# A change to a kernel

A Trainium2 kernel in raw Bass. Each change is traced through the code before it is run; then its result is given, and at the end why.

## The inputs

From the reference program:

~~~python
kernel_name = 'mk_adaln_ffn_d2_seqx_r4_0a4ad8'
~~~

The reference program's inputs, by name, type and shape:

~~~text
x: float32 [32, 64, 1024]
itok_B_0_15: int32 [32]
itok_B_2_6: int32 [32]
L0_cond_weights: float32 [16, 64, 64]
L0_ffn_W_base: float32 [1024, 1024]
L0_ffn_b_base: float32 [1024]
L0_ffn_enc0: float32 [32, 1024]
L0_ffn_enc1: float32 [8, 1024]
L0_ffn_coefs0: float32 [3, 1024, 32]
L0_ffn_coefs1: float32 [3, 1024, 8]
L0_ffn_mask0: bool [3, 1024, 32]
L0_ffn_mask1: bool [3, 1024, 8]
L1_cond_W_gate: float32 [2752, 1024]
L1_cond_W_up: float32 [2752, 1024]
L1_cond_W_down: float32 [1024, 2752]
L1_cond_A_gate: float32 [1, 16, 16, 1024]
L1_cond_B_gate: float32 [1, 16, 2752, 16]
L1_cond_A_up: float32 [1, 16, 16, 1024]
L1_cond_B_up: float32 [1, 16, 2752, 16]
L1_cond_A_down: float32 [1, 16, 16, 2752]
L1_cond_B_down: float32 [1, 16, 1024, 16]
L1_ffn_weight: float32 [1024, 1024]
L1_ffn_bias: float32 [1024]
~~~

## The kernel

This version passes the check below. Parts that the changes do not touch are left out, as marked.

~~~python
from contextlib import ExitStack
import concourse.bass as bass
from concourse import mybir
F32 = mybir.dt.float32
F32R = mybir.dt.float32r
U8 = mybir.dt.uint8
ALU = mybir.AluOpType
ACT = mybir.ActivationFunctionType
P = 128
H = 1024
KC = H // P
F = 2752
PT = 3
# ... lines 14 to 17 left out
G = 512
S = 64
NB = 32
NG = NB * S // G
# ... lines 22 to 25 left out
STACK = 3 * RL
# ... lines 27 to 31 left out
SPLIT_X, SPLIT_W, SPLIT_REM, SPLIT_GU, SPLIT_BD = 0, 4, 12, 13, 55
# ... lines 33 to 50 left out
START = 1
CONSTS = 4
S1_BANKS = ((0, 2), (2, 4), (4, 6))
OUT_BANKS = (0, 1, 2, 6, 7, 3, 4, 5)
X1_BANKS = {True: (6, 7, 0, 1, 0, 1, 2, 0), False: (6, 7, 0, 1, 2, 3, 0, 1)}
BESIDE = {0: ("B", 0), 1: ("B", 1), 2: ("B", 2), 3: ("AG", 0), 4: ("AU", 1), 5: ("REM", None), 6: ("G0", None)}
WEIGHT_BANKS = 2
# ... lines 58 to 66 left out
def build_layers(nc, x, cond_index, lora_index, cond_w, W_base, b_base, enc0, enc1, coefs, masks, fourier, scratch,
                 W_gate, W_up, W_down, A_gate, B_gate, A_up, B_up, A_down, B_down, sign_w, bias, identity,
                 own_batch, out):
    with ExitStack() as ctx:
        def sb(name, shape, dtype):
            return ctx.enter_context(nc.sbuf_tensor(name, shape, dtype))
        def sem(name):
            return ctx.enter_context(nc.semaphore(name))
        with ExitStack() as early:
            def early_sb(name, shape, dtype=F32):
                return early.enter_context(nc.sbuf_tensor(name, shape, dtype))[:]
# ... lines 78 to 88 left out
        with ExitStack() as late:
            late.enter_context(nc.sbuf_tensor("below_out", [P, 2 * KC * G + 7168], F32))
            out_sb = late.enter_context(nc.sbuf_tensor("out_sb", [P, G // 32, P], F32))
        x1 = sb("x1", [P, 2, KC, G], F32R)
        hidden = sb("hidden", [P, 9216], F32R)
# ... lines 94 to 100 stand in the diff
        split = sb("split", [P, SPLIT_SLOTS, 2, H], F32R)
        lora_b_rem = sb("lora_b_rem", [P, 3, 2, P], F32R)
        mix = sb("mix", [P, 2, 3, P], F32R)
        mixed = turned[:].rearrange("p (s k t) -> p s k t", s=2, k=KC)
        signs = turned[:].rearrange("p (m o) -> p m o", m=KC)
# ... lines 106 to 111 left out
        nat = sb("nat", [P, NAT_SLOTS, H], F32)
        nat_a = sb("nat_a", [P, 2, 4, 256], F32)
        nat_b = sb("nat_b", [P, 2, 4, 2, PT * RANK], F32)
        nat_b_rem = sb("nat_b_rem", [P, 2, 2, 2, RANK], F32)
        nat_ad = sb("nat_ad", [P, 4, 96], F32)
        nat_c = sb("nat_c", [P, 4, P], F32)
        acc = sb("acc", [P, 10, G], F32)
        gated = sb("gated", [P, G], F32)
        act_f = sb("act_f", [P, G], F32)
        own_sb = sb("own_sb", [P, GB + 4], F32)
        b_col = sb("b_col", [P, KC], F32)
        bias_col = sb("bias_col", [P, KC], F32)
        out_halves = [out_sb[:], nat_down[:].rearrange("p a b -> p (a b)")[:, 0:G // 32 * P]
                      .rearrange("p (n c) -> p n c", c=P)]
        ps = ctx.enter_context(nc.psum_tensor("ps", [P, 8, 512], F32))
        ident_in, const_in, const_set = sem("ident_in"), sem("const_in"), sem("const_set")
        coef_in, enc_in = sem("coef_in"), sem("enc_in")
        table_in = [sem(f"table_in{i}") for i in range(4)]
        base_in = [sem(f"base_in{i}") for i in range(BASE_SLOTS)]
        kept_step, wsum_done, g_psum, g_read = sem("kept_step"), sem("wsum_done"), sem("g_psum"), sem("g_read")
        base_turned, w_psum, w_added = sem("base_turned"), sem("w_psum"), sem("w_added")
        w_stored = [sem(f"w_stored{u}") for u in range(KC)]
        nat_full = [sem(f"nat_full{i}") for i in range(NAT_SLOTS)]
        nat_c_full = [sem(f"nat_c_full{p}") for p in range(4)]
        nat_down_full, nat_b_full = sem("nat_down_full"), sem("nat_b_full")
        nat_a_full = [sem("nat_a_full0"), sem("nat_a_full1")]
        nat_b_rem_full, nat_ad_full, nat_sign_full = sem("nat_b_rem_full"), sem("nat_ad_full"), sem("nat_sign_full")
        pool_passed = sem("pool_passed")
        plain_hi, plain_lo = sem("plain_hi"), sem("plain_lo")
        piece_turned, piece_hi, piece_lo = sem("piece_turned"), sem("piece_hi"), sem("piece_lo")
        mix_hi, mix_lo = sem("mix_hi"), sem("mix_lo")
        mixed_psum, mixed_hi, mixed_lo = sem("mixed_psum"), sem("mixed_hi"), sem("mixed_lo")
# ... lines 144 to 150 stand in the diff
        gate_psum, up_psum = sem("gate_psum"), sem("up_psum")
        gate_read, up_read = sem("gate_read"), sem("up_read")
# ... lines 153 to 158 stand in the diff
        block = ctx.enter_context(nc.Block())
        def nat_slot(g, n):
            return (NAT_UNITS * g + n) % NAT_SLOTS
        def nat_filled(g, q, n):
            return (PART_UNITS // NAT_SLOTS * q + (NAT_UNITS * g + n) // NAT_SLOTS + 1) * 128
        def is_last(q):
            return isinstance(q, int) and q == NQ - 1
        def piece_number(g, q, c):
# ... lines 167 to 172 stand in the diff
                for dst, src in ((b_col, b_base), (bias_col, bias)):
                    for hq in range(4):
                        with nc.allow_non_contiguous_dma(reason="1024 words, once"):
                            sp.dma_start(dst[32 * hq:32 * hq + 32, :], src.rearrange("(q k h) -> q h k", q=4, k=KC)[hq])\
                              .then_inc(const_in, 16)
            base_rows = W_base.rearrange("(oq u oo) (hq c) -> u hq oo oq c", oq=4, u=KC, hq=4)
            def load_base(u):
                if u >= BASE_SLOTS:
                    sp.wait_ge(base_turned, u - BASE_SLOTS + 1)
                for hq in range(4):
                    sp.dma_start(base[32 * hq:32 * hq + 32, u % BASE_SLOTS], base_rows[u, hq])\
                      .then_inc(base_in[u % BASE_SLOTS], 16)
            x_rows = x.rearrange("(n p) c -> n p c", p=P)
            part_rows = [a[0:FB, :].rearrange("(q fq ff j) (hq c) -> q ff fq j hq c", q=NQ, fq=4, j=PT, hq=4)
                         for a in (W_gate, W_up)]
            rest_rows = [a[FB:F, :].rearrange("(fq ff) (hq c) -> hq ff fq c", fq=2, hq=4) for a in (W_gate, W_up)]
            sign_rows = sign_w.rearrange("(b u o) (hq c) -> u hq o b c", u=KC, b=4, hq=4)
# ... lines 190 to 194 left out
            def free_nat(g, q, n):
                if n >= NAT_GU + 3:
                    name = ("nextG0", "nextU0", "nextG1", "U1", "G2", "U2")[n - NAT_GU - 3]
                    if n >= NAT_GU + 6:
                        sp.wait_ge(piece_turned, piece_number(g, q, first_of(name) + 2))
                    elif isinstance(q, int) and q == 0:
                        sp.wait_ge(piece_turned, piece_number(g, 0, first_of(name.removeprefix("next")) + 2))
                    else:
                        sp.wait_ge(piece_turned, piece_number(g, q - 1, first_of(name) + 2))
                elif n >= 3:
                    kind, what = before[n]
                    if kind == "plain":
                        sp.wait_ge(plain_lo, 12 * g + what + 1)
                    else:
                        sp.wait_ge(piece_turned, piece_number(g, 0, first_of(what) + 2))
            def nat_quadrant(g, hq, n):
                return nat[32 * hq:32 * hq + 32, nat_slot(g, n), :].rearrange("p (b c) -> p b c", b=4)
            def load_gate_up(g, q, n, part, k):
                free_nat(g, q, n)
                for hq in range(4):
                    src = part_rows[k % 2][bass.ds(part, 1), :, :, k // 2, hq, :].rearrange("a f b c -> (a f) b c")
                    sp.dma_start(nat_quadrant(g, hq, n), src).then_inc(nat_full[nat_slot(g, n)], 32)
            def load_down(part):
                for fq in range(4):
                    sp.dma_start(nat_down[32 * fq:32 * fq + 32],
                                 down_rows[bass.ds(part, 1), fq].rearrange("a h b c -> (a h) b c"))\
                      .then_inc(nat_down_full, 16)
            def load_sign_part(g, q):
                if not isinstance(q, int):
                    sp.wait_ge(piece_turned, piece_number(g, q - 1, first_of("Sq") + 2))
                elif q == 0:
                    sp.wait_ge(piece_turned, piece_number(g, 0, first_of("AU") + 2))
                else:
                    before_last = (NQ - 2, "Sq") if q == 6 else (NQ - 1, "S6")
                    sp.wait_ge(piece_turned, piece_number(g, before_last[0], first_of(before_last[1]) + 2))
                for hq in range(4):
# ... lines 231 to 237 stand in the diff
                    free_nat(g, 0, n)
                elif ahead is not None:
                    sp.wait_ge(piece_turned, piece_number(ahead, NQ - 1, first_of(("U1", "G2", "U2")[p]) + 2))
                sp.dma_start(nat[:, nat_slot(g, n), :], x_rows[4 * g + p]).then_inc(nat_full[nat_slot(g, n)], 128)
            def load_weight(g, u):
                n = NAT_W + u
# ... lines 244 to 255 stand in the diff
                    sp.dma_start(nat_down[32 * quadrant:32 * quadrant + 32, :, 0:32], down_rest[quadrant % 2])\
                      .then_inc(nat_down_full, 16)
            def load_part(g, q):
# ... lines 259 to 263 left out
                sp.wait_ge(piece_turned, piece_number(g, q, first_of("D2") + 2))
                load_down(q + 1)
                load_gate_up(g, q, NAT_GU + PART_UNITS + 2, q + 1, 2)
            def group(g):
                free_nat(g, 0, NAT_REM)
                for t in range(2):
                    for hq in range(4):
                        sp.dma_start(nat_quadrant(g, hq, NAT_REM)[:, 2 * t:2 * t + 2, :], rest_rows[t][hq])\
# ... lines 272 to 274 left out
                sp.wait_ge(out_stored[1], 64 * (START + g))
# ... lines 276 to 278 left out
                with sp.Fori(1, NQ - 1) as q:
# ... lines 280 to 285 left out
            sp.dma_start(act_f[:, 0:P], identity).then_inc(ident_in, 16)
            sp.dma_start(own_sb[:], own_batch).then_inc(ident_in, 16)
            for p in range(3):
                load_x(0, p)
            for i in range(2):
                sp.dma_start(coef[i], coefs[i].rearrange("e (p c) r -> p e (c r)", c=KC)).then_inc(coef_in, 16)
                sp.dma_start(coef_mask[i], masks[i].rearrange("e (p c) r -> p e (c r)", c=KC)).then_inc(coef_in, 16)
            load_x(0, 3)
            for n in range(3):
                sp.dma_start(enc[R0 * n:R0 * n + R0, :], enc0).then_inc(enc_in, 16)
                sp.dma_start(enc[3 * R0 + R1 * n:3 * R0 + R1 * n + R1, :], enc1).then_inc(enc_in, 16)
            table_rows = fourier.rearrange("(p c) n -> p c n", c=KC)
            for i in range(4):
                sp.dma_start(table[:, 2 * i:2 * i + 2], table_rows[:, 2 * i:2 * i + 2]).then_inc(table_in[i], 16)
            for u in range(BASE_SLOTS):
                load_base(u)
            for semaphore in out_stored:
                sp.sem_inc(semaphore, 64 * START)
# ... lines 304 to 306 left out
            sp.wait_ge(plain_lo, 4)
            for slot in range(NAT_SLOTS):
                sp.sem_inc(nat_full[slot], 128 * sum(nat_slot(0, n) == slot for n in range(NAT_W, NAT_W + KC)))
            for g in range(NG - 1):
# ... lines 311 to 313 left out
                load_x(g + 1, 3, g)
                load_weight(g + 1, 0)
                load_weight(g + 1, 1)
                store(g)
# ... lines 318 to 326 stand in the diff
                      for a in (B_gate, B_up)]
            b_rest = [a[0, :, FB:F, :].rearrange("a (fq ff) r -> a ff fq r", fq=2) for a in (B_gate, B_up)]
            ad_rows = A_down[0, :, :, 0:FB].rearrange("a r (q fq c) -> q a fq r c", q=NQ, fq=4)
            ad_last = A_down[0, :, :, FB:F].rearrange("a r (fq c) -> a fq r c", fq=2)
# ... lines 331 to 341 left out
            def load_a(index, a, slot):
                for b, i in enumerate(index):
                    pool.dma_start(nat_a[b % 2::2, slot, b // 2, :],
                                   a[0, bass.ds(i, 1)].rearrange("a r (hq c) -> hq (a r) c", hq=4))\
# ... lines 346 to 375 left out
            def group(g):
                index = chosen(lora_index, g)
                wait(piece_lo, START + LOW_PIECES * g)
                load_a(index, A_gate, 0)
                wait(piece_turned, PIECES * g)
                load_a(index, A_up, 1)
                load_b(index, 0)
# ... lines 383 to 389 stand in the diff
                load_ad(index, 0)
                with pool.Fori(0, NQ - 1) as q:
                    wait_turned(g, q - 1, "nextB", 3)
                    load_b(index, q + 1)
# ... lines 394 to 399 left out
            for g in range(NG - 1):
# ... lines 401 to 405 left out
            group(NG - 1)
        HALVES = ((slice(0, P // 2), slice(0, G // 2)), (slice(P // 2, P), slice(G // 2, G)))
        def rest_columns(kind):
            return lora_b_rem[:, kind].rearrange("p t (n f) -> p (t n) f", n=2)[:, 0::3, :]
        def rank_bank_pair(j):
            return ps[:, RANK_BANKS + j, 0:256].rearrange("p (s t) -> p s t", s=2)
        def rank_bank(row, word):
            return ps[row:row + 64, RANK_BANKS:RANK_BANKS + 4, P * word:P * word + P]
        def bank_of(c):
            return ps[:, T_BANK + c % 2, :]
        def down(s, m):
            return down_later[:, s, m - 1, :] if m else down_first[:, s, :]
# ... lines 418 to 422 left out
        def sign_target(u, half):
            return signs[:, 4 * half:4 * half + 4, bass.ds(P * u, P)]
        @block.scalar
        def _(act):
            def copy(dst, src):
                return act.activation(dst, src, ACT.Copy)
# ... lines 429 to 440 left out
            def plain_unit(g, i, n, m):
                act.wait_ge(nat_full[nat_slot(g, n)], nat_filled(g, 0, n))
                slot_read(g, 0, m)
                copy(*tiled(i, split[:, m % SPLIT_SLOTS, 0, :], nat[:, nat_slot(g, n), :])).then_inc(plain_hi, 1)
# ... lines 445 to 458 left out
            def sign_unit(g, q, name, u):
                c = first_of(name)
                for half in range(2):
                    piece(g, q, c + half, sign_target(u, half),
                          bank_of(c + half).rearrange("p (m o) -> p m o", m=4), ACT.Sign)
            def down_tile(g, q, j):
                c = first_of(f"D{j}")
                act.wait_ge(down_psum, START + DOWNS * g + STAGE * q)
                for half in range(2):
                    piece(g, q, c + half, down_w[:, 0, j, 4 * half:4 * half + 4, :],
                          bank_of(c + half).rearrange("p (m h) -> p m h", m=4))
            def lora_b_tiles(g, q, name, part, js=range(PT)):
                c = first_of(name)
                act.wait_ge(up_psum, START + TILES * g + PT * part)
                for j in js:
                    doubled(g, q, c + j, [lora_b[:, kind, j].rearrange("p t f -> p (t f)") for kind in range(2)],
                            bank_of(c + j)[:, 0:256])
            def cond(g, p):
                act.wait_ge(nat_c_full[p], 32 * (g + 1))
                act.wait_ge(mixed_psum, START + 8 * g + max(0, 2 * p - 2))
                copy(mix[:, p % 2, 0, :], nat_c[:, p, :]).then_inc(mix_hi, 1)
            def mixing(g, e):
                p, kh = e // 2, e % 2
                b0, b1 = S1_BANKS[e % 3]
                src = ps[:, b0:b1, :].rearrange("p a (k n t) -> p (a k) n t", k=2, n=2)
                act.wait_ge(mixed_psum, START + 8 * g + e + 1)
                copy(acc[:, 4 * kh:4 * kh + 4, P * p:P * p + P], src[:, :, 1, :]).then_inc(xt_copied, 1)
                copy(mixed[:, 0, 4 * kh:4 * kh + 4, P * p:P * p + P], src[:, :, 0, :]).then_inc(mixed_hi, 1)
            def x1_tile(g, u):
                act.wait_ge(x1_sum, 8 * g + u + 1)
                copy(x1[:, 0, u, :], acc[:, u, :]).then_inc(x1_hi, 1)
            def adapter_unit(g, name, n):
                c = first_of(name)
                for half in range(2):
                    piece(g, 0, c + half, pairs[:, 4 * half:4 * half + 4, :, n, :],
                          bank_of(c + half).rearrange("p (k j r) -> p k j r", k=4, j=4))
            def ranks(g):
                act.wait_ge(rank_psum, g + 1)
                act.wait_ge(out_sum, START + 8 * g)
# ... lines 498 to 504 stand in the diff
                        tokens = slice(P * j, P * j + P)
                        last = copy(lora_t[32 * j:32 * j + 32, n, :, tokens],
                                    act_f[32 * n:32 * n + 32, tokens].unsqueeze(1).to_broadcast([32, 2, P]))
                last.then_inc(rank_hi, 2)
            def down_ranks(g):
                act.wait_ge(ranks_added, g + 1)
                for (rows, tokens), (other, _) in zip(HALVES, HALVES[::-1]):
                    last = copy(gated[rows, tokens], act_f[other, tokens])
                last.then_inc(ranks_moved, 1)
                act.wait_ge(rank_sum, 3 * g + 3)
                for rows, tokens in HALVES:
                    last = copy(rest_in[rows, 0, tokens], act_f[rows, tokens])
                last.then_inc(rank_hi, 1)
            def act_rest(g):
                act.wait_ge(up_read, START + ACTS * g)
                act.wait_ge(rest_psum, g + 1)
                for (_, tokens), (other, _) in zip(HALVES, HALVES[::-1]):
                    last = act.activation(gated[other, tokens], ps[0:64, 2, tokens], ACT.Silu)
                last.then_inc(gate_read, 1)
                act.wait_ge(rank_lo, START + 3 * g + 2)
                copy(act_f[0:64, 256:512], ps[64:128, 2, 256:512]).then_inc(rest_moved, 1)
                act.wait_ge(up_read, START + ACTS * g + 1)
                for (_, tokens), (other, _) in zip(HALVES, HALVES[::-1]):
                    last = copy(rest_in[other, 0, tokens], act_f[other, tokens])
                last.then_inc(act_hi, 1)
            def act_tile(g, q, j):
                act.wait_ge(up_read, START + ACTS * g + PT * q + j + 1)
                act.wait_ge(gate_psum, TILES * g + PT * q + j + 1)
                act.activation(gated[:], ps[:, 2 * j % 3, :], ACT.Silu).then_inc(gate_read, 1)
                act.wait_ge(up_read, START + ACTS * g + PT * q + j + 2)
                copy(acts[:, 0, j, :], act_f[:]).then_inc(act_hi, 1)
            def last_weights(g, q, name, slot_of):
                c = first_of(name)
                for half in range(2):
                    cols = slice(512 * half, 512 * half + 512)
# ... lines 540 to 576 left out
            def made_unit(u):
                slot_read(0, 0, SPLIT_W + u)
                act.wait_ge(w_added, u + 1)
                copy(split[:, (SPLIT_W + u) % SPLIT_SLOTS, 0, :], base_t[:, u]).then_inc(plain_hi, 1)
# ... lines 581 to 593 left out
            def first_layer_all(g, making):
                act.wait_ge(out_psum, START + 8 * g)
                for u in range(KC):
# ... lines 597 to 607 left out
                    elif n is not None:
# ... lines 609 to 613 left out
                    elif name is not None:
# ... lines 615 to 620 left out
                doubled(g, 0, c, [rest_columns(kind) for kind in range(2)],
                        bank_of(c)[:, 0:P].rearrange("p (t f) -> p t f", t=2))
            def group(g, last):
                act.wait_ge(x1_psum, 8 * g + KC)
                act.wait_ge(out_stored[0], 64 * (START + g))
                ranks(g)
                unit(g, 0, "U0", SPLIT_GU + 1)
                unit(g, 0, "G1", SPLIT_GU + 2)
# ... lines 629 to 635 stand in the diff
                    part(g, q, False)
                part(g, NQ - 1, True)
                down_ranks(g)
                sign_unit(g, NQ - 1, "S7", 7)
                for m in range(KC):
                    if m == 1:
                        act.wait_ge(down_psum, START + DOWNS * (g + 1))
                    act.wait_ge(down_added, ADDED + DOWNS * (g + 1) - KC + m + 1)
                    copy(down(0, m), acc[:, m, :]).then_inc(down_hi, 1)
                if not last:
# ... lines 646 to 651 stand in the diff
            mixing_all(0, False)
            for u in range(3):
                made_unit(u)
                store_weight(u)
            store_weight(3)
            first_layer_all(0, True)
            for g in range(NG - 1):
                group(g, False)
            group(NG - 1, True)
        @block.vector
        def _(dve):
            def lo(dst, full, hi):
                return dve.tensor_tensor(dst, full, hi.bitcast(F32), ALU.subtract)
            def plain_unit(g, i, n, m):
                s = m % SPLIT_SLOTS
                dve.wait_ge(plain_hi, 12 * g + i + 1)
                lo(*tiled(i, split[:, s, 1, :], nat[:, nat_slot(g, n), :], split[:, s, 0, :])).then_inc(plain_lo, 1)
# ... lines 669 to 675 left out
            def piece_low(g, q, c, dst, src, hi):
                dve.wait_ge(piece_hi, piece_number(g, q, c) + 1)
                lo(dst, src, hi).then_inc(piece_lo, 1)
            def doubled_low(g, q, c, kinds, src):
                dve.wait_ge(piece_hi, piece_number(g, q, c) + 1)
                for kind, (rows, _) in enumerate(HALVES):
                    last = lo(kinds[2][rows], src[rows], kinds[kind][rows])
                last.then_inc(piece_lo, 1)
            def turn_unit(g, q, c, rows):
                for half in range(2):
                    turn(g, q, c + half, bank_of(c + half).rearrange("p (k b h) -> p k b h", k=4, b=4),
# ... lines 687 to 716 left out
            def b_down_unit(g, q):
                dve.wait_ge(nat_a_full[0], 128 * (2 * g + 2))
                c = first_of("BD")
                rows = nat_a[:, 0].rearrange("p a c -> p (a c)").rearrange("p (q m s r) -> p m q r s", q=4, m=KC, s=2)
                for half in range(2):
# ... lines 722 to 724 left out
                    for m4 in range(4):
                        for hq in range(4):
                            t = dve.transpose(bank_of(c + half)[:, P * m4 + 32 * hq:P * m4 + 32 * hq + 32],
                                              rows[:, 4 * half + m4, hq])
# ... lines 729 to 733 left out
            def down_tile(g, q, j):
                c = first_of(f"D{j}")
                dve.wait_ge(nat_down_full, 64 * (8 * g + q + 1))
                rows = nat_down[:].rearrange("p (q m) (f j) -> p m q f j", q=4, j=PT)
                for half in range(2):
                    turn(g, q, c + half, bank_of(c + half).rearrange("p (m q h) -> p m q h", m=4, q=4),
                         rows[:, 4 * half:4 * half + 4, :, :, j])
                for half in range(2):
                    ms = slice(4 * half, 4 * half + 4)
                    piece_low(g, q, c + half, down_w[:, 1, j, ms, :], bank_of(c + half).rearrange("p (m h) -> p m h", m=4),
                              down_w[:, 0, j, ms, :])
            def down_rest(g, q):
                c = first_of("DREM")
                dve.wait_ge(nat_down_full, 64 * (8 * g + 8))
                rows = nat_down[:, :, 0:32].rearrange("p (q m) f -> p m q f", q=4)
                for half in range(2):
                    turn(g, q, c + half, bank_of(c + half).rearrange("p (m q h) -> p m q h", m=4, q=4),
                         rows[:, 4 * half:4 * half + 4])
            def a_down_rest(g):
                c = first_of("ADREM")
                dve.wait_ge(nat_ad_full, 128 * (9 * g + 2))
# ... lines 755 to 761 stand in the diff
                dve.wait_ge(nat_ad_full, 128 * (9 * g + q + 3))
                turn(g, q, c, bank_of(c)[:, 0:PT * P].rearrange("p (j b a) -> p j b a", j=PT, b=4),
                     nat_ad[:].rearrange("p b (f j) -> p j b f", j=PT))
                piece_low(g, q, c, lora_ad[:, :, 1:3, :],
                          bank_of(c)[:, 0:PT * P].rearrange("p (j h r) -> p j h r", j=PT, h=2), lora_ad[:, :, 0::3, :])
            def lora_b_turn(g, q, name, j):
                c = first_of(name) + j
                rows = nat_b[:].rearrange("p t fq s (j r) -> p j (t fq) r s", j=PT)
                turn(g, q, c, bank_of(c)[:, 0:256].rearrange("p (n r s) -> p n r s", n=8, r=RANK), rows[:, j])
            def lora_b_low(g, q, name, j):
                c = first_of(name) + j
                doubled_low(g, q, c, [lora_b[:, kind, j].rearrange("p t f -> p (t f)") for kind in range(3)],
                            bank_of(c)[:, 0:256])
# ... lines 775 to 781 left out
            def lora_b_rest(g):
                c = first_of("BREM")
                dve.wait_ge(nat_b_rem_full, 256 * (g + 1))
                turn(g, 0, c, bank_of(c)[:, 0:P].rearrange("p (n r s) -> p n r s", n=4, r=RANK),
                     nat_b_rem[:].rearrange("p t fq s r -> p (t fq) r s"))
                doubled_low(g, 0, c, [rest_columns(kind) for kind in range(3)],
                            bank_of(c)[:, 0:P].rearrange("p (t f) -> p t f", t=2))
            def cond(g, p):
                dve.wait_ge(mix_hi, 4 * g + p + 1)
                lo(mix[:, p % 2, 2, :], nat_c[:, p, :], mix[:, p % 2, 0, :]).then_inc(mix_lo, 1)
            def mixing(g, e):
                p, kh = e // 2, e % 2
                b0, b1 = S1_BANKS[e % 3]
                src = ps[:, b0:b1, :].rearrange("p a (k n t) -> p (a k) n t", k=2, n=2)[:, :, 0, :]
                at = (slice(4 * kh, 4 * kh + 4), slice(P * p, P * p + P))
                dve.wait_ge(mixed_hi, 8 * g + e + 1)
                lo(mixed[:, 1, at[0], at[1]], src, mixed[:, 0, at[0], at[1]]).then_inc(mixed_lo, 1)
            def x1_total(g, u):
                dve.wait_ge(x1_psum, 8 * g + u + 1)
                dve.wait_ge(xt_copied, 8 * g + 8)
                dve.scalar_tensor_tensor(out=acc[:, u, :], in0=ps[:, X1_BANKS[g == 0][u], :], scalar=b_col[:, u:u + 1],
                                         in1=acc[:, u, :], op0=ALU.add, op1=ALU.add).then_inc(x1_sum, 1)
            def x1_low(g, u):
                dve.wait_ge(x1_hi, 8 * g + u + 1)
                lo(x1[:, 1, u, :], acc[:, u, :], x1[:, 0, u, :]).then_inc(x1_lo, 1)
            def ranks(g):
                whole, moved = (v[0:64, :].rearrange("p (j t) -> p j t", j=4) for v in (act_f, gated))
# ... lines 809 to 811 left out
                dve.tensor_tensor(whole, rank_bank(0, 1), moved, ALU.add).then_inc(rank_step, 1)
                dve.wait_ge(rank_step, 2 * g + 1)
                dve.tensor_tensor(whole, rank_bank(0, 0), whole, ALU.add).then_inc(rank_step, 1)
                dve.wait_ge(rank_step, 2 * g + 2)
                halves = act_f[0:64, :].rearrange("p (j h s) -> p j h s", j=4, h=2)
# ... lines 817 to 823 stand in the diff
                        to, tokens = 32 * ((j + 2) % 4), slice(P * j, P * j + P)
                        last = lo(lora_t[to:to + 32, n, 1, tokens], act_f[rows, tokens], rank_hi_words[rows, tokens])
                last.then_inc(rank_lo, 2)
            def down_columns(g):
                dve.wait_ge(down_added, ADDED + DOWNS * (g + 1) - KC)
                dve.wait_ge(act_lo, START + ACTS * (g + 1))
                dve.tensor_tensor(act_f[:].rearrange("p (h t) -> p h t", h=2), acc[:, KC:, 0:256], acc[:, KC:, 256:512],
                                  ALU.add).then_inc(ranks_added, 1)
            def down_ranks(g):
                dve.wait_ge(ranks_moved, g + 1)
                for rows, tokens in HALVES:
                    last = dve.tensor_tensor(act_f[rows, tokens], act_f[rows, tokens], gated[rows, tokens], ALU.add)
                last.then_inc(ranks_whole, 1)
                dve.wait_ge(ranks_whole, g + 1)
                for i, (rows, tokens) in enumerate(HALVES):
                    t = act_f[rows, tokens].rearrange("p (b s) -> p b s", b=4)
                    last = dve.tensor_tensor(t, t, own_sb[rows, 4 * i:4 * i + 4].unsqueeze(2).to_broadcast([64, 4, S]),
# ... lines 841 to 843 left out
                for rows, tokens in HALVES:
                    last = lo(rest_in[rows, 1, tokens], act_f[rows, tokens], rest_in[rows, 0, tokens])
                last.then_inc(rank_lo, 1)
            def act_rest(g):
                dve.wait_ge(gate_read, ACTS * g + 1)
                dve.wait_ge(rest_moved, g + 1)
                dve.tensor_tensor(act_f[64:128, 0:256], ps[64:128, 2, 0:256], gated[64:128, 0:256], ALU.mult)
                dve.tensor_tensor(act_f[0:64, 256:512], gated[0:64, 256:512], act_f[0:64, 256:512], ALU.mult)\
                   .then_inc(up_read, 1)
                dve.wait_ge(act_hi, ACTS * g + 1)
                for (_, tokens), (other, _) in zip(HALVES, HALVES[::-1]):
                    last = lo(rest_in[other, 1, tokens], act_f[other, tokens], rest_in[other, 0, tokens])
                last.then_inc(act_lo, 1)
            def act_tile(g, q, j):
# ... lines 858 to 861 left out
                dve.tensor_tensor(act_f[:], ps[:, (2 * j + 1) % 3, :], gated[:], ALU.mult).then_inc(up_read, 1)
                dve.wait_ge(act_hi, n + 1)
                lo(acts[:, 1, j, :], act_f[:], acts[:, 0, j, :]).then_inc(act_lo, 1)
            def down_first(g, i):
# ... lines 866 to 868 left out
                dve.tensor_copy(acc[:, i, :], ps[:, DOWN_BANKS[i], :]).then_inc(down_added, 1)
            def down_add(g, q, i):
# ... lines 871 to 873 left out
                dve.tensor_tensor(acc[:, i, :], ps[:, DOWN_BANKS[i], :], acc[:, i, :], ALU.add).then_inc(down_added, 1)
# ... lines 875 to 880 left out
            def down_low(g, m):
                dve.wait_ge(down_hi, 8 * g + m + 1)
                lo(down(1, m), acc[:, m, :], down(0, m)).then_inc(down_lo, 1)
            def part(g, q, last, add=down_add):
# ... lines 885 to 913 left out
                for i in range(3):
                    add(g, q, i)
                weight_unit(g, q, "nextU0", NAT_GU + 7, SPLIT_GU + 7)
                for i in range(3, 5):
                    add(g, q, i)
                weight_unit(g, q, "nextG1", NAT_GU + 8, SPLIT_GU + 8)
                for i in range(5, STAGE):
                    add(g, q, i)
            def out_tile(g, o, dst):
                dve.wait_ge(out_psum, START + 8 * g + o + 1)
                dve.wait_ge(out_sum, START + 8 * g + o)
                dve.scalar_tensor_tensor(out=gated[:], in0=ps[:, OUT_BANKS[o], :], scalar=bias_col[:, o:o + 1],
                                         in1=x1[:, 0, o, :].bitcast(F32), op0=ALU.add, op1=ALU.add).then_inc(out_read, 1)
                dve.wait_ge(out_read, START + 8 * g + o + 1)
                dve.wait_ge(out_turned, START + 8 * g + o)
# ... lines 929 to 934 stand in the diff
                    if p < 2:
                        cond(g, p)
            def first_weight_unit(g, u):
                plain_unit(g, 4 + u, NAT_W + u, SPLIT_W + u)
            def made_unit(u):
                s = (SPLIT_W + u) % SPLIT_SLOTS
                dve.wait_ge(plain_hi, 4 + u + 1)
                lo(split[:, s, 1, :], base_t[:, u], split[:, s, 0, :]).then_inc(plain_lo, 1)
            def mixing_all(g, weights, beside=None):
                for e in range(8):
                    if beside is not None:
# ... lines 946 to 954 left out
            def adapter_sum():
# ... lines 956 to 958 left out
                for i in range(2):
                    dve.wait_ge(kept_step, i + 1)
                    dve.tensor_tensor(coef[i][:, 0], kept[i][:, 0], kept[i][:, 1], ALU.add).then_inc(kept_step, 1)
                for i in range(2):
                    dve.wait_ge(kept_step, i + 3)
                    dve.tensor_tensor(coef[i][:, 1], coef[i][:, 0], kept[i][:, 2], ALU.add).then_inc(kept_step, 1)
# ... lines 965 to 974 left out
            def add_weight(u):
# ... lines 976 to 979 left out
                dve.tensor_tensor(tile, made[:, :, u % 2, :], tile, ALU.add).then_inc(w_added, 1)
            def stacked(dst, src, column, done):
# ... lines 982 to 985 left out
                for to, full in parts:
                    last = dve.scalar_tensor_tensor(out=to, in0=to.bitcast(F32), scalar=low, in1=full, op0=ALU.mult,
                                                    op1=ALU.add)
                last.then_inc(g_read, 1)
            def low_rank_rows(e):
# ... lines 991 to 1001 left out
                dve.tensor_copy(near, ps[0:STACK, 6, :]).then_inc(g_read, 1)
                dve.wait_ge(g_read, 3)
                dve.tensor_tensor(far, near, ps[0:STACK, 7, :], ALU.subtract).then_inc(g_read, 1)
                dve.wait_ge(g_read, 4)
                dve.tensor_tensor(near, ps[0:STACK, 7, :], near, ALU.add).then_inc(g_read, 1)
# ... lines 1007 to 1036 left out
            def beside_turn(g, u):
# ... lines 1038 to 1042 left out
                elif n is not None:
                    adapter_turn(g, name, n)
                elif name is not None:
                    weight_turn(g, 0, name, {"REM": NAT_REM, "G0": NAT_GU}[name])
            def beside_lows(g, u):
# ... lines 1048 to 1050 left out
                elif n is not None:
                    adapter_lows(g, name, n)
                elif name is not None:
                    unit_lows(g, 0, first_of(name), {"REM": SPLIT_REM, "G0": SPLIT_GU}[name])
            def group(g, last):
# ... lines 1056 to 1060 left out
                dve.wait_ge(out_stored[0], 64 * (START + g))
                part(g, 0, False, lambda g, q, i: down_first(g, i))
                with dve.Fori(1, NQ - 1) as q:
                    part(g, q, False)
                part(g, NQ - 1, True)
                for m in range(1, KC):
# ... lines 1067 to 1078 stand in the diff
            dve.memset(nat_c[:], 0.0).then_inc(const_set, 1)
            dve.memset(lora_b_rem[:].bitcast(F32), 0.0).then_inc(const_set, 1)
            dve.wait_ge(ident_in, 32)
            for s in range(2):
                dve.tensor_copy(mix[:, s, 1, :], act_f[:, 0:P]).then_inc(const_set, 1)
            dve.wait_ge(const_set, CONSTS)
            for semaphore in (piece_lo, mix_lo, up_read, out_read, out_sum, out_turned, rank_lo, act_lo):
# ... lines 1086 to 1092 left out
            for g in range(NG - 1):
                group(g, False)
            group(NG - 1, True)
        @block.tensor
        def _(pe):
# ... lines 1098 to 1103 left out
            def mixing(g, e, before):
# ... lines 1105 to 1108 left out
                if e < 3:
                    if before is not None:
# ... lines 1111 to 1114 left out
                for k in range(4):
# ... lines 1116 to 1121 left out
                    mm = pe.matmul(dst, xs[1], both, start=False, stop=True)
                mm.then_inc(mixed_psum, 1)
            def first_layer(g, u, half=None):
# ... lines 1125 to 1135 left out
                for k in range(KC):
# ... lines 1137 to 1139 left out
                    mm = product(ps[:, X1_BANKS[g == 0][u], t], stationary(m, k), [mixed[:, s, k, t] for s in range(2)],
                                 k == 0, k == KC - 1)
                if half != 0:
                    mm.then_inc(x1_psum, 1)
# ... lines 1144 to 1149 left out
            def of_x1(dst, m, last, wait=lambda k: None):
                for k in range(KC):
                    wait(k)
                    mm = product(dst, stationary(m, k), [x1[:, s, k, :] for s in range(2)], k == 0, last and k == KC - 1)
                return mm
            def ranks(g):
                wait_unit(g, 0, "AU")
                pe.wait_ge(x1_sum, 8 * g + 7)
                for k in range(KC):
                    pe.wait_ge(x1_lo, 8 * g + k + 1)
                    for j in range(4):
                        mm = pe.matmul(rank_bank_pair(j), pairs[:, k, j].rearrange("p w r -> p (w r)"),
                                       x1[:, :, k, P * j:P * j + P], start=(k == 0), stop=(k == KC - 1))
                mm.then_inc(rank_psum, 1)
            def gate_up_rest(g):
                wait_unit(g, 0, "REM")
                pe.wait_ge(rank_sum, 3 * g + 2)
                of_x1(ps[:, 2, :], SPLIT_REM, False).then_inc(rest_read, 1)
            def gate_up_rest_adapter(g):
# ... lines 1169 to 1171 left out
                for t in range(2):
                    mm = adapter_product(ps[:, 2, :], [lora_b_rem[:, kind, t, :] for kind in range(3)], t, t == 1)
                mm.then_inc(rest_psum, 1)
            def gate_up_weight(g, q, k, name, in_part, first=False):
# ... lines 1176 to 1179 left out
                elif j == 0:
# ... lines 1181 to 1184 left out
                of_x1(ps[:, k % 3, :], SPLIT_GU + k, False)
            def gate_up_adapter(g, q, k, first=False):
# ... lines 1187 to 1190 left out
                adapter_product(ps[:, k % 3, :], [lora_b[:, kind, j, t, :] for kind in range(3)], t, True)\
# ... lines 1192 to 1198 left out
            def down_part(g, q, last):
# ... lines 1200 to 1202 left out
                def ranks(half, js, stop):
                    tokens = HALVES[half][1]
                    for j in js:
                        mm = pe.matmul(ps[:, rank_banks[half], :].rearrange("p (s t) -> p s t", s=2),
                                       lora_ad[:, j, 2 * half:2 * half + 2, :].rearrange("p b r -> p (b r)"),
# ... lines 1208 to 1216 stand in the diff
                    for j in js:
                        mm = product(ps[:, banks[i], :], [down_w[:, s, j, m, :] for s in range(2)],
                                     [acts[:, s, j, :] for s in range(2)], j == 0, stop and j == PT - 1)
                    return mm
                def last_products(i):
                    for half, (_, tokens) in enumerate(HALVES):
                        mm = product(ps[:, banks[i], tokens], stationary(SPLIT_BD + half, i - 2),
                                     [rest_in[:, s, tokens] for s in range(2)], False, half == 1)
                    mm.then_inc(down_psum, 1)
# ... lines 1226 to 1268 left out
            def sign_product(g, o, m):
                for s in range(2):
                    mm = pe.matmul(ps[:, OUT_BANKS[o], :], signs[:, m, P * o:P * o + P], down(s, m),
                                   start=(m == 0 and s == 0), stop=(m == KC - 1 and s == 1))
                if m == KC - 1:
                    mm.then_inc(out_psum, 1)
# ... lines 1275 to 1284 left out
            def weight_pair(v):
# ... lines 1286 to 1291 left out
                for k in range(KC):
                    mm = pe.matmul(ps[:, WEIGHT_BANKS + k // 2, 256 * (k % 2):256 * (k % 2) + 256], enc_s[:, k],
                                   low_v[:, 2 * v:2 * v + 2], start=True, stop=True)
                mm.then_inc(w_psum, 1)
            def low_rank_product():
                pe.wait_ge(wsum_done, 2)
                for c in range(KC):
# ... lines 1299 to 1301 left out
                    mm = pe.matmul(ps[0:STACK, 6 + odd, :], wsum[:, c], table[:, c], start=(c < 2), stop=(c >= 6))
                mm.then_inc(g_psum, 1)
# ... lines 1304 to 1316 left out
            def group(g, last):
# ... lines 1318 to 1329 left out
                down_part(g, NQ - 1, True)
                pe.wait_ge(up_read, START + ACTS * (g + 1))
                pe.wait_ge(piece_hi, PIECES * (g + 1))
                for m in range(KC):
# ... lines 1334 to 1342 stand in the diff
            pe.wait_ge(const_set, CONSTS)
            for semaphore in (down_psum, mixed_psum, up_psum, out_psum):
                pe.sem_inc(semaphore, START)
            mixing_all(0, making=True)
            weight_pair(0)
            first_layer_all(0, True)
            for g in range(NG - 1):
                group(g, False)
            group(NG - 1, True)
# ... lines 1352 to 1355 left out
def shape_constants():
# ... lines 1357 to 1369 left out
    copy = np.where(row < 3 * R0, row // R0, (row - 3 * R0) // R1)
    pair = 0.5 * (row[:, None] % 2 == np.arange(2)[None, :])
    low = -(copy[:, None] == np.array([2, 1])[None, :]).astype(float)
# ... lines 1373 to 1398 left out
~~~

## The check

Each version is built for the chip and then run in the instruction-level simulator with its race detector on. The run must end, and the outputs must be finite and agree with the reference within bounds. A version can fail by a data race, a semaphore race, a deadlock, NaN or inf, wrong values, a read of memory that it has not written, or a refusal by the build. The simulator fills memory that was never written with NaN and refuses most reads of bytes that still belong to an earlier tile.

## Change 1, to the kernel above

~~~diff
--- before.py
+++ after.py
@@ -94,7 +94,7 @@
         lora_b = sb("lora_b", [P, 3, PT, 2, P], F32R)
         lora_t = sb("lora_t", [P, 2, 2, G], F32R)
         lora_ad = sb("lora_ad", [P, PT, 4, 64], F32R)
-        ad_rest = sb("ad_rest", [P, 2, 64], F32R)
+        ad_rest = sb("ad_rest", [P, 2, 2, 64], F32R)
         rest_in = sb("rest_in", [P, 2, G], F32R)
         nat_down = sb("nat_down", [P, 32, 96], F32)
         turned = sb("turned", [P, 2 * KC * G], F32R)
@@ -144,7 +144,7 @@
         xt_copied = sem("xt_copied")
         x1_psum, x1_sum, x1_hi, x1_lo = sem("x1_psum"), sem("x1_sum"), sem("x1_hi"), sem("x1_lo")
         rank_psum, rank_moved, rank_step = sem("rank_psum"), sem("rank_moved"), sem("rank_step")
-        rank_words, lora_t_zeroed = sem("rank_words"), sem("lora_t_zeroed")
+        rank_words, ranks_zeroed = sem("rank_words"), sem("ranks_zeroed")
         rank_sum, rank_hi, rank_lo = sem("rank_sum"), sem("rank_hi"), sem("rank_lo")
         ranks_added, ranks_moved, ranks_whole = sem("ranks_added"), sem("ranks_moved"), sem("ranks_whole")
         rest_read, rest_psum, rest_moved = sem("rest_read"), sem("rest_psum"), sem("rest_moved")
@@ -153,6 +153,7 @@
         act_hi, act_lo = sem("act_hi"), sem("act_lo")
         down_psum, down_added = sem("down_psum"), sem("down_added")
         down_hi, down_lo = sem("down_hi"), sem("down_lo")
+        x1_biased, last_half = sem("x1_biased"), sem("last_half")
         out_psum, out_read = sem("out_psum"), sem("out_read")
         out_sum, out_turned = sem("out_sum"), sem("out_turned")
         out_stored = [sem("out_stored0"), sem("out_stored1")]
@@ -167,6 +168,10 @@
             return PIECES * g + PART_PIECES * q + c
         def low_number(g, q, c):
             return LOW_PIECES * g + PART_LOWS * q + lows_before(c, LAST if is_last(q) else PART)
+        out_rows = out.rearrange("(g n t) (hq a c) -> g hq a t n c", g=NG, t=32, hq=4, a=2)
+        def last_store(n, hq):
+            tokens = slice(8 * n, 8 * n + 8)
+            return out_rows[NG - 1, hq, 1][:, tokens, :], out_halves[1][32 * hq:32 * hq + 32, tokens, :]
         @block.sync
         def _(sp):
             def constants():
@@ -231,7 +236,6 @@
                     sp.dma_start(nat_a[32 * hq:32 * hq + 32, 1],
                                  sign_rows[bass.ds(q, 1), hq].rearrange("a o b c -> (a o) b c"))\
                       .then_inc(nat_sign_full, 16)
-            out_rows = out.rearrange("(g n t) (hq a c) -> g hq a t n c", g=NG, t=32, hq=4, a=2)
             def load_x(g, p, ahead=None):
                 n = NAT_X + p
                 if p == 3:
@@ -244,12 +248,17 @@
                 free_nat(g, 0, n)
                 sp.wait_ge(w_stored[u], 16)
                 sp.dma_start(nat[:, nat_slot(g, n), :], scratch[u]).then_inc(nat_full[nat_slot(g, n)], 128)
-            def store(g):
-                for half in range(2):
+            def store(g, halves=range(2)):
+                for half in halves:
                     sp.wait_ge(out_turned, START + 8 * g + 4 * half + 4)
                     for hq in range(4):
                         sp.dma_start(out_rows[bass.ds(g, 1), hq, half].rearrange("a t n c -> (a t) n c"),
                                      out_halves[half][32 * hq:32 * hq + 32]).then_inc(out_stored[half], 16)
+            def store_last():
+                for n in range(2):
+                    sp.wait_ge(out_turned, START + 8 * NG + n)
+                    for hq in range(2):
+                        sp.dma_start(*last_store(n, hq)).then_inc(out_stored[1], 16)
             def load_down_rest(g):
                 sp.wait_ge(piece_turned, piece_number(g, NQ - 1, first_of("D2") + 2))
                 for quadrant in range(4):
@@ -318,9 +327,10 @@
                 for u in range(2, KC):
                     load_weight(g + 1, u)
             group(NG - 1)
-            store(NG - 1)
+            store(NG - 1, range(1))
+            store_last()
             for s in range(2):
-                sp.wait_ge(out_stored[s], 64 * (START + NG))
+                sp.wait_ge(out_stored[s], 64 * (START + NG + s))
         @block.gpsimd
         def _(pool):
             b_rows = [a[0, :, 0:FB, :].rearrange("a (q fq ff j) r -> q a ff fq (j r)", q=NQ, fq=4, j=PT)
@@ -383,7 +393,9 @@
                 load_rest(index)
                 if g == 0:
                     wait(w_added, KC)
-                    pool.memset(lora_t[:].bitcast(F32), 0.0).then_inc(lora_t_zeroed, 1)
+                    pool.memset(rest_in[:].bitcast(F32), 0.0).then_inc(ranks_zeroed, 1)
+                    pool.memset(ad_rest[:].bitcast(F32), 0.0).then_inc(ranks_zeroed, 1)
+                    pool.memset(lora_t[:].bitcast(F32), 0.0).then_inc(ranks_zeroed, 1)
                 wait_turned(g, 0, "AG", 2)
                 load_b_down(index)
                 wait_turned(g, 0, "ADREM", 1)
@@ -498,7 +510,7 @@
                 copy(gated[0:64, :].rearrange("p (j t) -> p j t", j=4), rank_bank(64, 0)).then_inc(rank_moved, 1)
                 act.wait_ge(rank_sum, 3 * g + 2)
                 copy(rank_hi_words, act_f[0:64, :]).then_inc(rank_words, 1)
-                act.wait_ge(lora_t_zeroed, 1)
+                act.wait_ge(ranks_zeroed, 3)
                 act.wait_ge(up_psum, START + TILES * g)
                 for n in range(2):
                     for j in range(4):
@@ -629,7 +641,7 @@
                 c = first_of("ADREM")
                 act.wait_ge(piece_turned, piece_number(g, 0, c) + 1)
                 for i, ((_, _), (other, _)) in enumerate(zip(HALVES, HALVES[::-1])):
-                    wrote = copy(ad_rest[other, i, :], bank_of(c)[other, 64 * i:64 * i + 64])
+                    wrote = copy(ad_rest[other, i, i, :], bank_of(c)[other, 64 * i:64 * i + 64])
                 wrote.then_inc(piece_hi, 1)
                 act_rest(g)
                 with act.Fori(0, NQ - 1) as q:
@@ -646,6 +658,11 @@
                     mixing_ahead(g + 1)
                     mixing_all(g + 1, True)
                     first_layer_all(g + 1, False)
+                    return
+                for n in range(2):
+                    act.wait_ge(out_turned, START + 8 * NG + n)
+                    for hq in range(2, 4):
+                        act.dma_start(*last_store(n, hq)).then_inc(out_stored[1], 16)
             act.wait_ge(const_set, 2)
             act.activation(gated[:, 0:1], lora_b_rem[:, 0, 0, 0:1].bitcast(F32), ACT.Silu)
             mixing_ahead(0)
@@ -755,7 +772,7 @@
                 turn(g, 0, c, bank_of(c)[:, 0:P].rearrange("p (b a) -> p b a", b=4), nat_ad[:, :, 0:32])
                 dve.wait_ge(piece_hi, piece_number(g, 0, c) + 1)
                 for i, ((_, _), (other, _)) in enumerate(zip(HALVES, HALVES[::-1])):
-                    last = lo(ad_rest[other, 1 - i, :], bank_of(c)[other, 64 * i:64 * i + 64], ad_rest[other, i, :])
+                    last = lo(ad_rest[other, i, 1 - i, :], bank_of(c)[other, 64 * i:64 * i + 64], ad_rest[other, i, i, :])
                 last.then_inc(piece_lo, 1)
             def a_down_tiles(g, q):
                 c = first_of("AD")
@@ -817,7 +834,7 @@
                 own = own_sb[0:64, GB + 2:GB + 4].unsqueeze(1).unsqueeze(3).to_broadcast([64, 4, 2, S])
                 dve.tensor_tensor(halves, halves, own, ALU.mult).then_inc(rank_sum, 2)
                 dve.wait_ge(rank_words, g + 1)
-                dve.wait_ge(lora_t_zeroed, 1)
+                dve.wait_ge(ranks_zeroed, 3)
                 for n in range(2):
                     rows = slice(32 * n, 32 * n + 32)
                     for j in range(4):
@@ -929,6 +946,24 @@
                 dve.tensor_tensor(act_f[:], gated[:], x1[:, 1, o, :].bitcast(F32), ALU.add).then_inc(out_sum, 1)
                 dve.wait_ge(out_sum, START + 8 * g + o + 1)
                 dve.transpose(dst, act_f[:].rearrange("p (n t) -> p n t", t=32)).then_inc(out_turned, 1)
+            def biased(o):
+                dve.wait_ge(down_lo, 8 * (NG - 1) + o + 1)
+                dve.scalar_tensor_tensor(out=acc[:, o, :], in0=x1[:, 0, o, :].bitcast(F32), scalar=bias_col[:, o:o + 1],
+                                         in1=x1[:, 1, o, :].bitcast(F32), op0=ALU.add, op1=ALU.add).then_inc(x1_biased, 1)
+            def last_out_tile(o, half=None):
+                n = START + 8 * (NG - 1) + o
+                if half == 0:
+                    dve.wait_ge(last_half, 1)
+                else:
+                    dve.wait_ge(out_psum, n + 1)
+                dve.wait_ge(x1_biased, o + 1)
+                dve.wait_ge(out_turned, n + (half or 0))
+                t = slice(0, G) if half is None else slice(256 * half, 256 * half + 256)
+                dve.tensor_tensor(act_f[:, t], ps[:, OUT_BANKS[o], t], acc[:, o, t], ALU.add).then_inc(out_sum, 1)
+                dve.wait_ge(out_sum, n + 1 + (half or 0))
+                c = slice(32 * (o % 4), 32 * (o % 4) + 32)
+                dve.transpose(out_halves[o // 4][:, t.start // 32:t.stop // 32, c],
+                              act_f[:, t].rearrange("p (n t) -> p n t", t=32)).then_inc(out_turned, 1)
             def mixing_ahead(g):
                 for p in range(3):
                     plain_unit(g, p, NAT_X + p, SPLIT_X + p)
@@ -1067,12 +1102,21 @@
                     down_low(g, m)
                 if not last:
                     mixing_ahead(g + 1)
+                if last:
+                    for o in range(8):
+                        biased(o)
                 for half in range(2):
                     dve.wait_ge(out_stored[half], 64 * (START + g))
                     if half:
                         dve.wait_ge(piece_turned, piece_number(g, NQ - 1, first_of("DREM") + 2))
                     for o in range(4 * half, 4 * half + 4):
-                        out_tile(g, o, out_halves[half][:, :, 32 * (o % 4):32 * (o % 4) + 32])
+                        if not last:
+                            out_tile(g, o, out_halves[half][:, :, 32 * (o % 4):32 * (o % 4) + 32])
+                        elif o < 7:
+                            last_out_tile(o)
+                        else:
+                            for tokens in range(2):
+                                last_out_tile(o, tokens)
                 if not last:
                     mixing_all(g + 1, True)
                     first_layer_all(g + 1, False)
@@ -1208,9 +1252,8 @@
                                        acts[:, :, j, tokens], start=(j == 0), stop=(stop and j == PT - 1))
                     return mm
                 def ranks_rest(half):
-                    rows, tokens = HALVES[1 - half][0], HALVES[half][1]
                     return pe.matmul(ps[:, rank_banks[half], :].rearrange("p (s t) -> p s t", s=2),
-                                     ad_rest[rows].rearrange("p b r -> p (b r)"), rest_in[rows, :, tokens],
+                                     ad_rest[:, half].rearrange("p b r -> p (b r)"), rest_in[:, :, HALVES[half][1]],
                                      start=False, stop=True)
                 def tiles(i, js, stop=True):
                     m = i - 2 if last else i
@@ -1334,9 +1377,17 @@
                     pe.wait_ge(down_lo, 8 * g + m + 1)
                     for o in range(4):
                         sign_product(g, o, m)
-                for o in range(4, 8):
+                for o in range(4, 7 if last else 8):
                     for m in range(KC):
                         sign_product(g, o, m)
+                if last:
+                    for half in range(2):
+                        tokens = slice(256 * half, 256 * half + 256)
+                        for m in range(KC):
+                            for s in range(2):
+                                mm = pe.matmul(ps[:, OUT_BANKS[7], tokens], signs[:, m, 7 * P:], down(s, m)[:, tokens],
+                                               start=(m == 0 and s == 0), stop=(m == KC - 1 and s == 1))
+                        mm.then_inc((last_half, out_psum)[half], 1)
                 if not last:
                     mixing_all(g + 1, g)
                     first_layer_all(g + 1, False)
~~~

### Trace

1. Hunks in order.
- `ad_rest` grows from [P,2,64] to [P,2,2,64], 512 B more per partition.
- `lora_t_zeroed` becomes `ranks_zeroed`.
- New semaphores `x1_biased` and `last_half`.
- `out_rows` moves out of the sync block, and `last_store` is added.
- `store` takes `halves`; `store_last` issues 4 DMAs from sync.
- The final wait becomes `64 * (START + NG + s)`.
- GpSimd makes three memsets: `rest_in`, `ad_rest`, `lora_t`.
- ScalarE and VectorE wait for `ranks_zeroed` 3.
- The `ad_rest` writes gain an index.
- ScalarE issues 4 final DMAs.
- VectorE gains `biased` and `last_out_tile`.
- `ranks_rest` reads all 128 partitions.
- TensorE makes the last output tile in two 256-token halves, in bank `OUT_BANKS[7]` = 5.

2. Is the adapter product unchanged? `HALVES[0]` is rows 0:64, tokens 0:256. For i=0, ScalarE writes `ad_rest[64:128, 0, 0]` and VectorE writes `ad_rest[64:128, 0, 1]`. For i=1, rows 0:64 of index 1 get words 1 and 0. `ranks_rest(0)` takes `ad_rest[:, 0]`, nonzero only in rows 64:128, which are the rows the old code chose. The remaining rows are zero, so the stale words that `down_ranks` left in `rest_in[0:64, :, 0:256]` contribute 0. In group 0 those words come from the memset and are finite. The values agree.

3. Do the memsets come before the partial writes? ScalarE's `ranks(g)` waits `ranks_zeroed` 3 before its code reaches ADREM. VectorE does the same in its `ranks`. The three increments make exactly 3, and all are needed, so completion order among the Q7 cores does not matter. TensorE reads follow those writes through the piece and activation semaphores. A remaining question is whether the memset regions still hold early tensors: the early layout is left out. `wait(w_added, KC)` stands before all three memsets, and the printed lines show no overlap.

4. Could the wider `rest_in` read meet a writer? `down_ranks` writes the formerly unread rows only after `ranks_added`. `down_columns` gives that after `down_added` covers the rank banks of both halves, hence after both `ranks_rest` matmuls. In the next group those words stay untouched until the same point. That closes the WAR.

5. `biased(o)` overwrites `acc[:, o]`. It waits `down_lo` 8(NG-1)+o+1. `down_low(m)` read `acc` itself and had waited for ScalarE's `down_hi`, so both readers are finished. `x1` slots 0 and 1 are only read. `x1_biased` reaches 8, and `last_out_tile(o)` waits o+1, which covers the same-engine read-after-write. The operands are SBUF with a [P,1] scalar, and both tensor inputs start at partition 0.

6. Counts for the last group, with n = 1+8(NG-1)+o. Tiles 0 to 6 each add one to `out_sum` and `out_turned`. For o=7, half 0 waits `out_turned` 8(NG-1)+8, which is START plus 8(NG-1)+7 transposes. It raises `out_turned` to START+8NG; half 1 waits that value and raises it to START+8NG+1. `out_sum` waits are n+1 and n+2, matching. `store_last` waits START+8NG and START+8NG+1, also matching.

7. Stores: slice n covers blocks 8n to 8n+8, that is 256 tokens, as `t.start // 32` gives 0 and 8. Columns 32*3 to 128 complete the 128-wide `c`. hq 0 and 1 go from sync, 2 and 3 from ScalarE, so all four quadrants are stored. While the n=0 DMAs read blocks 0:8, VectorE transposes into 8:16: disjoint bytes. Eight DMAs add 128 to `out_stored[1]`, from 64(START+NG-1) to 64(START+NG+1), as the final wait for s=1 asks. Half 0 adds 64 and meets START+NG. Waiting for the full total tells that all landed.

8. `act_f`: each tile's sum waits for the previous transpose through `out_turned`. Half 1 writes columns 256:512 after half 0's transpose finished. Nothing is left open there.

9. Now the split last tile on TensorE. For half 0 it issues 16 matmuls to `ps[:, 5, 0:256]`, the last with `then_inc(last_half, 1)`. With no wait between, it issues half 1: 16 matmuls to `ps[:, 5, 256:512]`. The first has `start=True`. It clears the bits of all of bank 5 but not the data, and half 0 is already complete, so the values survive.

10. What orders VectorE's read of half 0 against those writes? `last_out_tile(7, 0)` takes the branch `dve.wait_ge(last_half, 1)` and not the `out_psum` wait. Its other waits, `x1_biased` 8 and `out_turned` from tile 6, are VectorE's own. It then runs `dve.tensor_tensor(act_f[:, t], ps[:, OUT_BANKS[o], t], ...)` on bank 5, columns 0:256, all four quadrants.

11. Is there a reverse edge, TensorE waiting for VectorE? The printed loop for half 1 has no wait. So after `last_half` TensorE streams 16 matmuls of 256 columns while VectorE reads the same bank. The Trainium skill's page on PSUM says two engines on one bank and quadrant at once collide even at disjoint columns, raising an error and mostly giving the reader wrong data; it asks for guarding by bank. Different columns do not save this.

12. Can VectorE be so late that the overlap vanishes? If its tile 6 work ends after half 1's matmuls, the accesses miss each other in time. Nothing orders them even then. Once VectorE has caught up, `last_half` releases it directly into half 1's stream. The printed code elsewhere separates readers within a bank: `rest_moved` keeps VectorE out of bank 2 until ScalarE has read it.

13. Half 1 itself waits `out_psum` START+8NG. Tiles 0 to 6 give seven increments and half 1 gives the eighth, so that read is sound. Tiles 4 to 6 use banks 7, 3, 4, different from 5.

14. Weighing: counts, zero fill, stores and `acc` reuse close. The one open pair is VectorE's read of bank 5, columns 0:256, against TensorE's half 1 writes to bank 5. It has no ordering in either direction. The bytes are disjoint, so a byte-only detector would let it through; a bank-level one reports it. The forecast is a PSUM bank conflict in the last output tile.

Verdict before the run: it fails with a data race (chance of passing: 30 in 100).

### Result

The version failed with a data race.

~~~text
PsumBankConflict: PSUM bank conflict (core 0): DVE READ(ps) and the earlier PE WRITE(ps) both use PSUM bank 5, partitions 0-31, and nothing orders them: the earlier instruction is PE instruction #9080 and engine DVE is only synchronized with PE instructions through #9064.
Prior Instruction I-15466 :  PE Matmult out=[dt.float32@ps_set+2816:[[4096, 128], [1, 256]]] in=[dt.float32r@hidden_set+6912:[[9216, 128], [1, 256]], dt.float32r@turned_set+8064:[[8192, 128], [1, 128]]] start_tensor_calc=False stop_tensor_calc=True tile_size=(128, 128) tile_position=(0, 0)  update:S[out_psum]++1
Current Instruction I-9381 : DVE TensorTensor wait:S[out_turned]>=32 out=[dt.float32@act_f_set:[[512, 128], [1, 256]]] in=[dt.float32@ps_set+2560:[[4096, 128], [1, 256]], dt.float32@acc_set+3584:[[5120, 128], [1, 256]]] op=AluOpType.add  update:S[out_sum]++1
~~~

## Trying a fix

Step 11 found it. Offset 2560 is bank 5, column 0, read on `out_turned` 32 = 1+24+7; 2816 is column 256, written by PE #9080, sixteen past the synchronized #9064. Half 1 needs another bank: `OUT_BANKS[0]`, once `out_sum` says tile 0 was read.

~~~diff
--- before.py
+++ after.py
@@ -960,5 +960,6 @@
                 dve.wait_ge(out_turned, n + (half or 0))
                 t = slice(0, G) if half is None else slice(256 * half, 256 * half + 256)
-                dve.tensor_tensor(act_f[:, t], ps[:, OUT_BANKS[o], t], acc[:, o, t], ALU.add).then_inc(out_sum, 1)
+                bank = OUT_BANKS[0 if half == 1 else o]
+                dve.tensor_tensor(act_f[:, t], ps[:, bank, t], acc[:, o, t], ALU.add).then_inc(out_sum, 1)
                 dve.wait_ge(out_sum, n + 1 + (half or 0))
                 c = slice(32 * (o % 4), 32 * (o % 4) + 32)
@@ -1384,7 +1385,9 @@
                     for half in range(2):
                         tokens = slice(256 * half, 256 * half + 256)
+                        if half:
+                            pe.wait_ge(out_sum, START + 8 * g + 1)
                         for m in range(KC):
                             for s in range(2):
-                                mm = pe.matmul(ps[:, OUT_BANKS[7], tokens], signs[:, m, 7 * P:], down(s, m)[:, tokens],
+                                mm = pe.matmul(ps[:, OUT_BANKS[(7, 0)[half]], tokens], signs[:, m, 7 * P:], down(s, m)[:, tokens],
                                                start=(m == 0 and s == 0), stop=(m == KC - 1 and s == 1))
                         mm.then_inc((last_half, out_psum)[half], 1)
~~~

Half 1 now goes to bank 0 while VectorE reads bank 5. The new wait, START + 8 * g + 1, is reached by tile 0's sum, which needs only TensorE's earlier products, so no cycle arises; later `out_sum` increments follow the counted one. VectorE reads half 1 from the same bank 0 after `out_psum`. The remaining risk is a fault in the final stores, which the stopped run had not reached. Their counts agree, so a pass is likely. Chance of passing: 90 in 100.

The patched version passed the check.

The run confirms that the split last tile with its halves in banks 5 and 0 passes the check, final stores included; the patched version was not run on a chip. The patch cures the fault and keeps the overlap. One phrase in the forecast is false: tile 0's sum "needs only TensorE's earlier products". It also waits for `x1_biased`, `out_turned` and `out_stored[0]`, none of which depends on half 1.

## Why change 1 failed

The rule that decides the case is in both the message and the Trainium skill's PSUM page: different engines must be kept apart by bank and quadrant, even when their bytes are disjoint. Before the change, `sign_product` raised `out_psum` only at a tile's last matmul, and `out_tile` waited for it, so no TensorE write of that tile was left when VectorE read its bank.

By that page an overlap in time on a chip raises a collision error and mostly gives the reader wrong data. The chip case is not run.

The trace in hindsight. The forecast before the first run was right, for the right cause. Steps 9 to 11 decided it, and they hold. Step 3's remark on early tensors under the memset regions rested on left-out lines. The failing result settles step 14's doubt whether the detector works by bank. The patched version keeps the zero fill, the stores and the `acc` reuse unchanged, and its check reported no fault in them.

To carry over. When one output tile is split so that VectorE can read the first part early, check that TensorE's next part goes to another PSUM bank or only to other quadrants of that bank, or waits for the read; disjoint columns of one bank do not separate the engines.
